# A change to a kernel

A Trainium2 kernel in raw Bass. Each change is traced through the code before it is run; then its result is given, and at the end why.

## The inputs

From the reference program:

~~~python
kernel_name = 'mk_seq_preln_d2_jaxref_r8_5ddeb3'
~~~

The reference program's inputs, by name, type and shape:

~~~text
L0_attn_hidden_states: float32 [2, 1024, 128]
L0_attn_q_w: float32 [128, 128]
L0_attn_k_w: float32 [128, 128]
L0_attn_v_w: float32 [128, 128]
L0_attn_b_w: float32 [128, 4]
L0_attn_qc_w: float32 [128, 1, 4]
L0_attn_kc_w: float32 [128, 1, 4]
L0_attn_vc_w: float32 [128, 1, 4]
L0_attn_fir_w1: float32 [128, 1, 1]
L0_attn_fir_w3: float32 [128, 1, 3]
L0_attn_fir_w7: float32 [128, 1, 7]
L0_attn_fir_w31: float32 [128, 1, 31]
L0_attn_mlp_w1: float32 [224, 128]
L0_attn_mlp_b1: float32 [128]
L0_attn_mlp_w2: float32 [128, 24]
L0_attn_mlp_b2: float32 [24]
L0_attn_gate_log_temp: float32 [4]
L0_attn_onorm_w: float32 [32]
L0_attn_o_w: float32 [128, 128]
L0_ffn_router_w: float32 [8, 128]
L0_ffn_router_b: float32 [8]
L0_ffn_gate_w: float32 [8, 512, 128]
L0_ffn_up_w: float32 [8, 512, 128]
L0_ffn_down_w: float32 [8, 128, 512]
L1_attn_Wq: float32 [128, 128]
L1_attn_bq: float32 [128]
L1_attn_Wk: float32 [128, 128]
L1_attn_bk: float32 [128]
L1_attn_Wv: float32 [128, 128]
L1_attn_bv: float32 [128]
L1_attn_Wo: float32 [128, 128]
L1_attn_bo: float32 [128]
L1_ffn_Wr: float32 [8, 128]
L1_ffn_W1: float32 [8, 128, 512]
L1_ffn_b1: float32 [8, 512]
L1_ffn_Wo: float32 [512, 128]
L1_ffn_bo: float32 [128]
L1_ffn_gamma: float32 [128]
L1_ffn_beta: float32 [128]
~~~

## The kernel

This version passes the check below. Parts that the changes do not touch are left out, as marked.

~~~python
import numpy as np
import concourse.bass as bass
import concourse.mybir as mybir
from concourse.alu_op_type import AluOpType as ALU
F32 = mybir.dt.float32
BF16 = mybir.dt.bfloat16
I32 = mybir.dt.int32
ACT = mybir.ActivationFunctionType
X = mybir.AxisListType.X
P = 128
B, L, D = 2, 1024, 128
T = B * L
NT = T // P
NTB = L // P
BLK = 512
NB = T // BLK
TPB = BLK // P
# ... lines 18 to 34 left out
class Count:
    def __init__(self, nc, name):
        self.sem, self.n = nc.alloc_semaphore(name), 0
    def on(self, instruction, by=1):
        instruction.then_inc(self.sem, by)
        self.n += by
        return self.n
class Core:
    def __init__(self, nc):
# ... lines 44 to 47 left out
        self.psum = nc.alloc_psum_tensor("psum", [P, 8, BLK], F32)
# ... lines 49 to 60 left out
    def keep(self, name, shape, dtype=F32):
        self.mem[name] = self.nc.alloc_sbuf_tensor(name, shape, dtype)
    def sb(self, name, shape, dtype=F32):
        self.mem[name] = self.arena.take(shape, dtype)
        return self.mem[name]
    def load(self, name, source, shape, dtype=F32):
        self.loads.on(self.sp.dma_start(self.sb(name, shape, dtype)[:], source), 16)
def dve_step(c, instruction):
    c.own_dve.on(instruction)
    c.dve.wait_ge(c.own_dve.sem, c.own_dve.n)
def norm_dve(c, x, eps, landed):
    dve, own, k = c.dve, c.own_dve, c.turn
    bn, mv, rs, xn = c.mem["bn"], c.mem["mv"], c.mem["rs"], c.mem["xn"]
    for t in range(NT):
        if t % TPB == 0 and landed:
            dve.wait_ge(*landed[t // TPB])
        own.on(dve.bn_stats(bn[:, t, :], x[:, t, :]))
    dve.wait_ge(own.sem, own.n)
    for t in range(NT):
        own.on(dve.bn_aggr(mv[:, t, :], bn[:, t, :]))
    dve.wait_ge(own.sem, own.n)
# ... lines 82 to 87 left out
def norm_pe(c, banks):
    pe, ps, k, xn, ident = c.pe, c.psum, c.turn, c.mem["xn"], c.mem["ident"]
    for b in range(NB):
        pe.wait_ge(c.sem("n_row"), NT * k + TPB * (b + 1))
        if b >= len(banks):
            pe.wait_ge(c.sem("n_xnt"), NB * k + b - len(banks) + 1)
        for j in range(TPB):
            mm = pe.transpose(ps[:, banks[b % len(banks)], j * P:(j + 1) * P], xn[:, TPB * b + j, :], ident[:])
        mm.then_inc(c.sem("n_turned"), 1)
def norm_act(c, banks, out_at):
    act, ps, k, rs = c.act, c.psum, c.turn, c.mem["rs"]
    act.wait_ge(c.sem("n_var"), k + 1)
    act.activation(rs[:], rs[:], ACT.Sqrt).then_inc(c.sem("n_root"), 1)
    for b in range(NB):
        act.wait_ge(c.sem("n_turned"), NB * k + b + 1)
        act.copy(out_at(b), ps[:, banks[b % len(banks)], :]).then_inc(c.sem("n_xnt"), 1)
# ... lines 104 to 110 left out
def logits_pe(c, name, weights):
    pe, ps, S = c.pe, c.psum, c.sem
    tokens = c.mem["xnT"][:, 0:T].rearrange("p (t q i) -> p t q i", q=4, i=32)
    pe.wait_ge(S("n_xnt"), NB * (c.turn + 1))
    for q in range(4):
        mm = pe.matmul(ps[32 * q:32 * q + 32, 2, :], weights, tokens[:, :, q, :], start=True, stop=True, skip_group_check=True)
    mm.then_inc(S(name + "_lgt"), 1)
def route_pe(c, name, top):
    pe, ps, s, S = c.pe, c.psum, c.mem, c.sem
# ... lines 120 to 125 left out
    step = 2 * TPB
# ... lines 127 to 133 left out
def route_act(c, name):
    c.act.wait_ge(c.sem(name + "_gap"), 1)
    c.act.activation(c.mem["l2"][:], c.mem["l2"][:], ACT.Exp).then_inc(c.sem(name + "_gexp"), 1)
def route_dve(c, name, bias, top):
    s, dve, own, ps, S = c.mem, c.dve, c.own_dve, c.psum, c.sem
# ... lines 139 to 169 left out
    before, total = ps[:, 3, 0:NT * NE], ps[:, 4, 0:NT * NE]
# ... lines 171 to 180 left out
    dve_step(c, dve.tensor_tensor(more[:], count, s["mult"][:].unsqueeze(1).broadcast_to([P, NE, NT]), ALU.is_gt))
# ... lines 182 to 185 left out
    own.on(dve.tensor_tensor(end[:], begin[:], tiles[:], ALU.add))
# ... lines 187 to 190 left out
    for k, mask in enumerate(masks):
        own.on(dve.tensor_tensor(pick2[:, k], row[:], mask[:], ALU.mult))
    dve.wait_ge(own.sem, own.n)
    dve_step(c, dve.tensor_reduce(rowf[:], pick2[:], X, ALU.add))
    dve_step(c, dve.tensor_copy(whole[:, 0], rowf[:]))
    own.on(dve.tensor_scalar(whole[:, 1], whole[:, 0], 7, None, ALU.logical_shift_right))
    dve_step(c, dve.tensor_scalar(whole[:, 0], whole[:, 0], P - 1, None, ALU.bitwise_and))
    own.on(dve.tensor_copy(s["tile_b"][:], whole[:, 1]))
# ... lines 199 to 202 left out
    step = 2 * TPB
# ... lines 204 to 210 left out
    after, owner, expert = s["after"], s["owner"], s["expert"]
# ... lines 212 to 219 left out
    own.on(dve.tensor_scalar(s["source"][:], tok[:], -1.0, 0.0, ALU.add, ALU.max))
# ... lines 221 to 224 left out
def route_pool(c, name, top):
    s, pool, S = c.mem, c.pool, c.sem
    n, step, values = width_of(top), 2 * TPB, s["values"]
# ... lines 228 to 249 left out
def experts_pe(c, name, top, gated):
    pe, ps, m, S = c.pe, c.psum, c.mem, c.sem
# ... lines 252 to 254 left out
    turned, copied, up, again = (S(f"{name}_{w}") for w in ("turned", "copied", "up", "again"))
# ... lines 256 to 258 left out
    pe.wait_ge(S(name + "_weights"), c.weights)
    def turn_x(a):
        pe.wait_ge(landed[a.slot], 16 * (a.turn + 1))
        pe.transpose(ps[:, 6, 0:P], xs[:, a.slot, :], ident[:]).then_inc(turned, 1)
# ... lines 263 to 289 left out
def experts_dve(c, name, top, gated):
    dve, ps, m, S = c.dve, c.psum, c.mem, c.sem
    n, xt, sg, h, y = tiles_of(top), m["e_xt"], m["e_sg"], m["e_h"], m["e_y"]
    stored = [S(f"{name}_stored{k}") for k in range(SLOTS)]
    turned, copied, up, again, acted = (S(f"{name}_{w}") for w in ("turned", "copied", "up", "again", "acted"))
    hidden, down, ready = (S(f"{name}_{w}") for w in ("hidden", "down", "ready"))
    dve.wait_ge(S(name + "_weights"), c.weights)
    def turn_x(a):
        dve.wait_ge(turned, a.t + 1)
# ... lines 299 to 319 left out
def experts_act(c, name, top, gated):
    act, ps, m, S = c.act, c.psum, c.mem, c.sem
# ... lines 322 to 324 left out
    for s in range(n + 2):
# ... lines 326 to 332 left out
        if g.there:
            act.wait_ge(hturned, g.t + 1)
            act.copy(ht[:], ps[:, 4, :]).then_inc(hcopied, 1)
def experts_pool(c, name, top, src, dst):
    pool, m, S = c.pool, c.mem, c.sem
# ... lines 338 to 340 left out
    turned, ready = S(name + "_turned"), S(name + "_ready")
    pool.wait_ge(S(name + "_rows"), 16)
    pool.wait_ge(S(name + "_placed"), 1)
    def gather(t):
        if t >= SLOTS:
            pool.wait_ge(turned, t - SLOTS + 1)
# ... lines 347 to 362 left out
def results_sp(c, name, top, rows):
    for k in range(SLOTS):
        c.sp.wait_ge(c.sem(f"{name}_stored{k}"), 16 * len(range(k, tiles_of(top), SLOTS)))
    for n in range(NB):
        for k in range(top):
            back = rows[k * T:(k + 1) * T].rearrange("(p t) d -> p t d", p=P)[:, n * TPB:(n + 1) * TPB, :]
            c.sp.dma_start(c.mem["e_back"][:, k, n * TPB:(n + 1) * TPB, :], back).then_inc(c.sem(f"{name}_back{n}{k}"), 16)
def sorted_memory(c, w, top, up):
# ... lines 371 to 378 left out
    for name, shape in (("lo", [P, NT, NE]), ("wide", [P, NT, 32]), ("eq", [P, NT, NE]), ("best", [P, NT]),
# ... lines 380 to 388 left out
        c.sb(name, shape)
    for name, shape in (("at_lane", [P, top * NT, P]), ("at_tile", [P, top * NT, n]), ("carry", [P, top * NT, 2, n]),
                        ("values", [P, 2, top * NT]), ("lanes_b", [P, P]), ("tiles_b", [P, n]), ("lane_b", [P, top, NT]),
                        ("tile_b", [P, top, NT])):
        c.sb(name, shape, BF16)
    c.sb("found", [P, 2, n])
    c.sb("source", [P, n], I32)
    c.sb("target", [P, n], I32)
    c.sb("whole", [P, 2, top, NT], I32)
    c.sb("expert", [1, n], I32)
    c.own_pool.on(c.pool.memset(c.mem["ones"][:], 1.0))
    for name in ("scan0", "scan1"):
        c.own_pool.on(c.pool.memset(c.mem[name][:], 0.0))
    c.filled = c.own_pool.n
def ffn0_memory(c, w):
# ... lines 404 to 406 left out
    c.sb("e_down", [P, NE, F])
# ... lines 408 to 412 left out
def ffn0_sp(c, w):
    for name in ("up", "down"):
        c.sp.dma_start(c.mem["e_" + name][:], w["f0_" + name]).then_inc(c.sem("f0_weights"), 16)
    c.weights = 32
    rows_out_sp(c, "f0", 0)
    results_sp(c, "f0", 2, c.rows_y[0])
def ffn0_dve(c, x):
    dve, own = c.dve, c.own_dve
# ... lines 421 to 425 left out
    for n in range(NB):
        for k in range(2):
            dve.wait_ge(c.sem(f"f0_back{n}{k}"), 16)
            for t in range(n * TPB, (n + 1) * TPB):
                own.on(dve.scalar_tensor_tensor(x[:, t, :], c.mem["e_back"][:, k, t, :], c.mem["g"][:, k, t:t + 1], x[:, t, :],
                                                ALU.mult, ALU.add))
            dve.wait_ge(own.sem, own.n)
# ... lines 433 to 449 left out
def ffn1_memory(c, w):
# ... lines 451 to 454 left out
    c.sb("e_down", [P, 1, F])
    c.sb("f1_off", [P, NT])
    c.sb("e_bias", [P, NE, F])
def ffn1_sp(c, w, x, out):
# ... lines 459 to 461 left out
    c.weights = 48
    rows_out_sp(c, "f1", 1)
    results_sp(c, "f1", 1, c.rows_y[1])
    for n in range(NB):
        c.sp.wait_ge(c.sem("f1_done"), n + 1)
        c.sp.dma_start(block_of(out, n), x[:, n * TPB:(n + 1) * TPB, :]).then_inc(c.sem("out"), 16)
    c.sp.wait_ge(c.sem("out"), 16 * NB)
def ffn1_dve(c, x):
    m, dve, own, S = c.mem, c.dve, c.own_dve, c.sem
# ... lines 471 to 479 left out
    for n in range(NB):
        dve.wait_ge(S(f"f1_back{n}0"), 16)
        yb = y[:, n * TPB:(n + 1) * TPB, :]
        dve_step(c, dve.tensor_tensor(yb, yb, back[:, n * TPB:(n + 1) * TPB, :], ALU.add))
        for t in range(n * TPB, (n + 1) * TPB):
            own.on(dve.bn_stats(bn[:, t, :], y[:, t, :]))
        dve.wait_ge(own.sem, own.n)
        for t in range(n * TPB, (n + 1) * TPB):
            own.on(dve.bn_aggr(mv[:, t, :], bn[:, t, :]))
    dve.wait_ge(own.sem, own.n)
# ... lines 490 to 493 left out
    for n in range(NB):
        at = slice(n * TPB, (n + 1) * TPB)
        dve.wait_ge(S("f1_scaled"), n + 1)
        dve_step(c, dve.tensor_tensor(back[:, at, :], back[:, at, :], bc("f1_gamma", TPB), ALU.mult))
        dve.tensor_tensor(x[:, at, :], x[:, at, :], back[:, at, :], ALU.add).then_inc(S("f1_done"), 1)
def ffn1_act(c):
    m, act, S = c.mem, c.act, c.sem
# ... lines 501 to 506 left out
    for t in range(NT):
        z = act.activation(back[:, t, :], y[:, t, :], ACT.Identity, scale=rs[:, t:t + 1], bias=off[:, t:t + 1])
        if t % TPB == TPB - 1:
# ... lines 510 to 529 left out
NH, HD = 16, 8
NG = 4
HG = NH // NG
# ... lines 533 to 543 left out
def attn1_memory(c, w):
# ... lines 545 to 551 left out
    c.sb("a1_part", [P, 4, 3, BLK], BF16)
    c.sb("a1_v", [P, NT, D])
    c.sb("a1_q", [P, NG, HG, L], BF16)
    c.sb("a1_k", [P, NG, HG, L], BF16)
    c.sb("a1_va", [P, NTB, NH, 32])
    c.sb("a1_p", [P, 3 * HG, BLK])
    c.sb("a1_o", [P, B * NG * QH, BLK])
    c.mem["a1_t"] = c.mem["a1_o"][:, 8:16, :].rearrange("p (n k) t -> p n k t", k=2)
    c.sb("a1_mx", [P, 2, HG * 4])
    c.sb("a1_mn", [P, 2, HG * 4])
    c.sb("a1_ms", [P, 3, 32], BF16)
    c.sb("a1_mt", [P, 3, 32], BF16)
    c.sb("a1_rd", [P, 2, NTB, HG])
# ... lines 565 to 570 left out
def attn1_pe(c):
    pe, ps, m, S = c.pe, c.psum, c.mem, c.sem
# ... lines 573 to 587 left out
    def project_v(b):
        pe.wait_ge(S("n_xnt"), NB * c.turn + NB)
        for j in range(TPB):
            mm = pe.matmul(ps[:, 3 + b, j * D:(j + 1) * D], xnT[:, (b * TPB + j) * P:(b * TPB + j + 1) * P],
# ... lines 592 to 595 left out
        k, bank = g % NG, 3 + 2 * (n % 2)
# ... lines 597 to 609 left out
        mm = pe.matmul(ps[:, bank + half, :], q[rows, k, h, (qh * 4 + qt) * P:(qh * 4 + qt + 1) * P],
                       kk[rows, k, h, half * BLK:(half + 1) * BLK], start=True, stop=True)
# ... lines 612 to 635 left out
    def out_turned(n):
# ... lines 637 to 641 left out
        for j in range(NTB):
            mm = pe.transpose(ps[:, 3 + 2 * k + j // TPB, j % TPB * P:(j % TPB + 1) * P],
                              o[:, n * QH + j // TPB, j % TPB * P:(j % TPB + 1) * P], m["ident"][:])
# ... lines 645 to 676 left out
    for b in range(NB):
        pe.wait_ge(S("a1_at"), (b // QH + 1) * NG)
        for j in range(TPB):
            mm = pe.transpose(ps[:, b % 3, j * P:(j + 1) * P], m["xn"][:, b * TPB + j, :], m["ident"][:])
# ... lines 681 to 683 left out
    for b in range(NB):
        pe.wait_ge(S("a1_ct"), b + 1)
        for j in range(TPB):
            mm = pe.matmul(ps[:, 3 + b, j * D:(j + 1) * D], xnT[:, (b * TPB + j) * P:(b * TPB + j + 1) * P],
                           m["a1_wo"][:], start=True, stop=True)
        mm.then_inc(S("a1_out"), 1)
def attn1_dve(c, x):
    dve, own, ps, m, S = c.dve, c.own_dve, c.psum, c.mem, c.sem
# ... lines 692 to 694 left out
    def project(n):
# ... lines 696 to 699 left out
        own.on(dve.scalar_tensor_tensor(t[:, 0, :], ps[:, bank1, :], m["a1_bcol"][:, b1:b1 + 1],
# ... lines 701 to 714 left out
        bank, e = 3 + 2 * (n % 2), 2 * g + qh
# ... lines 716 to 748 left out
    for b in range(NB):
        dve.wait_ge(S("a1_out"), b + 1)
        xb = x[:, b * TPB:(b + 1) * TPB, :]
        own.on(dve.tensor_tensor(xb, xb, ps[:, 3 + b, :].rearrange("p (t d) -> p t d", d=D), ALU.add))
def attn1_act(c):
    act, ps, m, S = c.act, c.psum, c.mem, c.sem
# ... lines 755 to 757 left out
    def leading(n):
# ... lines 759 to 761 left out
        act.copy(m["a1_part"][:, n % 4, 0, :], m["a1_t"][:, n % 4, 0, :]).then_inc(S("a1_h0"), 1)
    def following(n):
# ... lines 764 to 767 left out
        act.copy(m["a1_part"][:, n % 4, 1, :], m["a1_t"][:, n % 4, 1, :]).then_inc(S("a1_h1"), 1)
# ... lines 769 to 775 left out
        for k, bank in enumerate(banks_of(n)):
# ... lines 777 to 779 left out
    def project_v(b):
        act.wait_ge(S("a1_vp"), b + 1)
        act.copy(m["a1_v"][:, b * TPB:(b + 1) * TPB, :], ps[:, 3 + b, :].rearrange("p (t d) -> p t d", d=D)).then_inc(S("a1_v"), 1)
# ... lines 783 to 799 left out
    for u in range(G * U):
        for h in range(HG):
# ... lines 802 to 805 left out
            act.activation(pt[:, (u % 3) * HG + h, :], ps[:, n % 3, :], ACT.Exp, scale=float(HD) ** -0.5).then_inc(S("a1_exp"), 1)
        if u > 1 and u % NTB == 1:
            act.wait_ge(S("a1_pv"), u - 1)
            act.copy(o[:, u // NTB - 1, :], ps[:, 7, :]).then_inc(S("a1_o"), 1)
    act.wait_ge(S("a1_pv"), G * U)
    act.copy(o[:, G * QH - 1, :], ps[:, 7, :]).then_inc(S("a1_o"), 1)
    for b in range(NB):
        act.wait_ge(S("a1_att"), b + 1)
        act.copy(m["xnT"][:, b * BLK:(b + 1) * BLK], ps[:, b % 3, :]).then_inc(S("a1_ct"), 1)
def pool_step(c, instruction):
    c.own_pool.on(instruction)
    c.pool.wait_ge(c.own_pool.sem, c.own_pool.n)
def attn1_pool(c, x):
    pool, own, m, S = c.pool, c.own_pool, c.mem, c.sem
# ... lines 820 to 846 left out
    def values(st):
# ... lines 848 to 850 left out
        at = slice(k * HG * HD, (k + 1) * HG * HD)
        pool.tensor_tensor(va[:, :, k * HG:(k + 1) * HG, 0:HD],
                           v[:, b * NTB:(b + 1) * NTB, at].rearrange("p t (h d) -> p t h d", d=HD),
                           m["a1_bv"][:, at].rearrange("p (h d) -> p h d", d=HD).unsqueeze(1).broadcast_to([P, NTB, HG, HD]),
# ... lines 855 to 886 left out
def attn1_sp(c):
    nc, sp, m, S = c.nc, c.sp, c.mem, c.sem
# ... lines 889 to 903 left out
    def load(what, base, k, at, to, sem):
        sp.dma_start((q, kk)[what][base:base + KR, k, :, to],
                     scr[what][k * HG:(k + 1) * HG, :, :, at].rearrange("h d r t -> (d r) h t")).then_inc(S(sem), 16)
# ... lines 907 to 953 left out
            group(0, g, f"a1_two{g}")
    for qh in range(2):
        sp.wait_ge(S(f"a1_mrow{qh}"), 16 * G)
def attn1(c, w, x):
    attn1_sp(c)
    attn1_pe(c)
    attn1_act(c)
    attn1_dve(c, x)
    attn1_pool(c, x)
def attn1_layout(a, out):
    swap = np.arange(D).reshape(-1, 2)[:, ::-1].reshape(-1)
    for n in ("q", "k"):
        out[f"a1_w{n}"] = a[f"L1_attn_W{n}"].T
        out[f"a1_w{n}s"] = a[f"L1_attn_W{n}"][swap].T
    out["a1_wv"] = a["L1_attn_Wv"].T
    out["a1_wo"] = a["L1_attn_Wo"].T
    bq, bk = a["L1_attn_bq"], a["L1_attn_bk"]
    out["a1_bcol"] = np.stack([bq, bq[swap], bk, bk[swap]], 1)
    out["a1_bv"], out["a1_bo"] = a["L1_attn_bv"], a["L1_attn_bo"]
    f = np.float32
    inv = (f(1.0) / f(10000.0) ** (np.arange(0, HD, 2, dtype=f) / f(HD))).astype(f)
    ang = np.repeat(np.arange(L, dtype=f)[:, None] * inv[None, :], 2, axis=1).T
    sign = np.where(np.arange(HD) % 2 == 0, f(-1), f(1))[:, None]
    out["a1_cos"] = np.tile(np.cos(ang), (NH, 1)).astype(f)
    out["a1_sin"] = np.tile(np.sin(ang) * sign, (NH, 1)).astype(f)
H0, DK = 4, 32
CH = 32
NCH = L // CH
S6 = 6
PAD = 32
GR = NCH // 4
QT, KTOK, AT, TT, VBTOK, KBTOK = range(6)
EYE, WT, QS = 0, 1, 2
W_, SUO = (0, 5), ((1, 2), (3, 4))
ORD = (0, 2, 1, 3)
HID = {0: 6, 2: 7, 1: 0, 3: 5}
SUMS = {0: 6, 2: 7, 1: 1, 3: 2}
LOGIT = 6
WB = (3, 4, 7)
TB = (6, 4)
BRANCH = (5, 1, 2, 3, 4)
NU = len(BRANCH)
MS = (1, 2, 0, 5)
OUT = (6, 3, 4, 7)
BS, BU, BO = (slice(k * CH, (k + 1) * CH) for k in range(3))
FIRS = ((1, 0, 1), (2, 1, 2), (3, 3, 8))
UNITS = ((5,), (1, 2), (3, 0))
HEADS = [slice(32 * h, 32 * h + 32) for h in range(H0)]
def attn0_memory(c, w):
    for n, shape in (("w3", [D, 3, D]), ("bw", [D, D]), ("w1x", [D, D]), ("w1s", [P, D]), ("w2", [D, 24]),
                     ("b1", [D, 1]), ("tapc", [D, 2, 4]), ("ow", [D, D]), ("onorm", [D, 1]), ("fw1", [D, 1]), ("fw", [P, 44]),
                     ("heads", [P, P]), ("sel", [P, S6, 32]), ("strict", [P, CH]), ("incl", [P, CH]), ("diag", [P, CH])):
        c.load("a0_" + n, w["a0_" + n], shape)
    c.load("a0_b2", w["a0_b2"].partition_broadcast(P), [P, 24])
    c.load("a0_temp", w["a0_temp"].partition_broadcast(P), [P, H0])
    c.load("a0_eye", w["a0_eye"].partition_broadcast(P), [P, CH * CH])
    c.sb("a0_wf", [D, 4, D])
    c.sb("a0_wfir", [P, 44, 32])
    c.sb("a0_eps", [P, 2])
    c.sb("a0_tt", [P, 3, H0])
    c.sb("a0_lo", [P, NT, 24])
# ... lines 1015 to 1021 stand in the diff
    m["bt"] = a.take([P, T])
    m["asub"] = m["bt"].rearrange("p (b i j) -> p b i j", b=B, i=CH)
    ttf = a.take([P, B * CH * CH])
    m["tt"] = ttf.rearrange("p (b i j) -> p b i j", b=B, i=CH)
    m["taps"] = ttf[:, 0:4 * D].rearrange("p (j d) -> p j d", j=4)
    c.loads.on(c.sp.dma_start(ttf[:, 0:4 * D], w["a0_taps"].partition_broadcast(P)), 16)
    opf = a.take([P, NCH * B * 6 * CH])
    m["op"] = opf.rearrange("p (n b o i) -> p n b o i", b=B, o=6, i=CH)
    m["tmp"] = opf[:, 0:NB * 4 * BLK].rearrange("p (j s t) -> p j s t", j=NB, s=4)
    nz = 2 * B * (L + 3)
    m["z2"] = opf[:, 0:nz].rearrange("p (s b t) -> p s b t", s=2, b=B)
    m["csum"] = opf[:, nz:nz + 4 * BLK].rearrange("p (k s t) -> p k s t", k=2, s=2)
    brf = a.take([P, S6 * T])
    m["br"] = brf.rearrange("p (s t) -> p s t", s=S6)
    m["kk"] = m["br"][:, 0:3, :]
    m["am"] = brf[:, 3 * T:4 * T].rearrange("p (b i n) -> p b i n", b=B, i=CH)
    m["part"] = a.take([P, NB, BLK])
    sqf = a.take([P, 2 * BLK])
    m["sq"] = sqf.rearrange("p (k t) -> p k t", k=2)
    m["kbuf"] = sqf[:, 0:6 * P].rearrange("p (b s t) -> p b s t", b=2, s=3)
    m["xp"] = m["xnT"][:, 0:B * (L + 3)].rearrange("p (b t) -> p b t", b=B)
    m["xnd"] = m["xn"][:].rearrange("p t d -> p (t d)")
    m["ab"] = m["a0_eye"][:].rearrange("p (k t) -> p k t", k=2)
    m["sbuf"] = a.take([P, 2, B, 3, CH])
    m["st"] = a.take([P, B, CH])
    m["uh"] = a.take([P, B, CH])
    end = a.top
    a.top = begin
    m["stt"] = a.take([P, NB, BLK])
    m["sqb"] = a.take([P, 2, BLK])
    m["fu"] = a.take([P, T])
    m["hg"] = a.take([P, T])
    m["expand"] = a.take([P, S6, D])
    m["fw1row"] = a.take([P, D])
    m["spread"] = a.take([P, S6, D], BF16)
    m["spread0"] = a.take([P, 3, D], BF16)
    m["rest0"] = a.take([P, D])
    m["ident_b"] = a.take([P, P], BF16)
    m["parts"] = a.take([P, NT, 3, 24], BF16)
    m["rest"] = a.take([P, NT, 24])
    m["turned"] = a.take([P, NB, BLK], BF16)
# ... lines 1063 to 1065 left out
def block_sl(n):
    return slice(n * BLK, (n + 1) * BLK)
def key_query(n):
    return 1 - n // NB, block_sl(n % NB)
def attn0_sp(c):
    sp, m, S = c.sp, c.mem, c.sem
# ... lines 1072 to 1081 left out
def attn0_pool(c):
    pool, m, S = c.pool, c.mem, c.sem
    v4, kk, op, br, tmp, stt, fu, w1s = (m[n] for n in ("v4", "kk", "op", "br", "tmp", "stt", "fu", "a0_w1s"))
# ... lines 1085 to 1100 left out
    ex, rest, parts = m["expand"][0:72], m["rest0"][0:72], m["spread0"][0:72]
# ... lines 1102 to 1107 left out
    pool_step(c, pool.tensor_copy(parts[:, 0, :], rest))
    pool_step(c, pool.tensor_tensor(rest, rest, parts[:, 0, :], ALU.subtract))
    pool_step(c, pool.tensor_copy(parts[:, 1, :], rest))
    pool.tensor_tensor(parts[:, 2, :], rest, parts[:, 1, :], ALU.subtract).then_inc(S("a0_tables"), 1)
    pool.wait_ge(S("a0_tables"), 1)
    for j in (0, 1):
        n = ORD[j]
        pool.wait_ge(S("a0_hc"), j + 1)
        pool.tensor_tensor(stt[:, n, :], stt[:, n, :], m["part"][:, n, :], ALU.add).then_inc(S("a0_hfull"), 1)
    for j in (0, 1):
        n = ORD[j]
# ... lines 1119 to 1123 left out
    for j in (0, 1):
        t, to = tmp[:, j], fu[:, block_sl(ORD[j])]
        for u in range(1, NU):
            pool.wait_ge(S("a0_mul"), j * NU + u + 1)
            add = pool.tensor_tensor(to, to, t[:, u - 1, :], ALU.add)
            if u < NU - 1:
# ... lines 1130 to 1132 left out
    for j in (2, 3):
        t = tmp[:, j]
        pool.wait_ge(S("a0_mul"), j * NU + 4)
        pool.tensor_tensor(t[:, 1, :], t[:, 1, :], t[:, 2, :], ALU.add).then_inc(S("a0_sum"), 1)
        if j == 2:
            pool.wait_ge(S("a0_mul"), j * NU + 5)
            pool.wait_ge(S("a0_sum"), 1)
            pool.tensor_tensor(t[:, 1, :], t[:, 1, :], t[:, 3, :], ALU.add).then_inc(S("a0_sum"), 1)
def attn0_dve(c, x):
    dve, own, ps, m, S = c.dve, c.own_dve, c.psum, c.mem, c.sem
# ... lines 1143 to 1176 left out
    own.on(dve.tensor_tensor(xnd, br[:, 5, :], bt[:], ALU.mult))
    for n in range(2 * NB):
        s, sl = key_query(n)
        dve.wait_ge(S("a0_rn"), n + 1)
        dve.tensor_tensor(kk[:, s, sl], kk[:, s, sl], ps[:, n, :], ALU.mult).then_inc(S("a0_qk"), 1)
        if s == 1:
            dve.wait_ge(S("a0_qk"), n + 1)
            own.on(dve.tensor_tensor(kk[:, 2, sl], kk[:, 1, sl], bt[:, sl], ALU.mult))
    dve.wait_ge(own.sem, own.n)
    dve.wait_ge(S("a0_qk"), 2 * NB)
    for b in range(B):
        for g in range(GR):
# ... lines 1189 to 1191 left out
            own.on(dve.tensor_tensor(am[:, b, :, 4 * g:4 * g + 4].rearrange("p i n -> p n i"), prods[:, :, 1, :],
# ... lines 1193 to 1199 left out
        dve.wait_ge(own.sem, own.n)
# ... lines 1201 to 1209 left out
    for i in range(1, CH):
# ... lines 1211 to 1214 left out
        m["a0_solve"].append(own.n)
# ... lines 1216 to 1221 left out
        bank = SUO[n % 2]
# ... lines 1223 to 1240 left out
    stt, sqb, fu, part, tmp, lo, mh = (m[n] for n in ("stt", "sqb", "fu", "part", "tmp", "a0_lo", "a0_m"))
    def logits(e):
        at = slice(8 * e, 8 * e + 8)
        lh = lo[:, at, :]
        lo6 = lh.rearrange("p t (h s) -> p (t h) s", h=H0)
        lo4 = lh.rearrange("p t (h s) -> p t h s", h=H0)
        mx = mh[:, 32 * e:32 * e + 32]
        dve.wait_ge(S("a0_logit"), e + 1)
        dve_step(c, dve.tensor_tensor(lh, ps[:, LOGIT, e * 192:e * 192 + 192].rearrange("p (t k) -> p t k", k=24),
                                      m["a0_b2"][:].unsqueeze(1).broadcast_to([P, 8, 24]), ALU.add))
        dve.wait_ge(S("a0_temperature"), 3)
        dve_step(c, dve.tensor_tensor(lo4, lo4, g2.unsqueeze(1).unsqueeze(3).broadcast_to([P, 8, H0, S6]), ALU.mult))
        dve_step(c, dve.tensor_reduce(mx, lo6, X, ALU.max))
        dve.tensor_tensor(lo6, lo6, mx.unsqueeze(2).broadcast_to([P, 32, S6]), ALU.subtract).then_inc(S("a0_lm"), 1)
    def weights(e):
        lo6 = lo[:, 8 * e:8 * e + 8, :].rearrange("p t (h s) -> p (t h) s", h=H0)
        mx = mh[:, 32 * e:32 * e + 32]
        dve.wait_ge(S("a0_lexp"), e + 1)
        dve_step(c, dve.tensor_reduce(mx, lo6, X, ALU.add))
        dve_step(c, dve.reciprocal(mx, mx))
        dve_step(c, dve.tensor_tensor(lo6, lo6, mx.unsqueeze(2).broadcast_to([P, 32, S6]), ALU.mult))
        at = slice(8 * e, 8 * e + 8)
        whole, rest, parts = lo[:, at, :], m["rest"][:, at, :], m["parts"][:, at]
        dve_step(c, dve.tensor_copy(parts[:, :, 0, :], whole))
        dve_step(c, dve.tensor_tensor(rest, whole, parts[:, :, 0, :], ALU.subtract))
        dve_step(c, dve.tensor_copy(parts[:, :, 1, :], rest))
        dve.tensor_tensor(parts[:, :, 2, :], rest, parts[:, :, 1, :], ALU.subtract).then_inc(S("a0_wts"), 1)
    logits(0)
    dve.wait_ge(S("a0_oc"), B * NCH)
    for j in (2, 3):
        n = ORD[j]
        dve.wait_ge(S("a0_stat"), 20 + j + 1)
        dve.tensor_tensor(stt[:, n, :], ps[:, SUMS[n], :], part[:, n, :], ALU.add).then_inc(S("a0_full"), 1)
    weights(0)
    for j in (2, 3):
        n = ORD[j]
        dve.wait_ge(S("a0_full"), j - 1)
# ... lines 1278 to 1290 stand in the diff
            if u == 2 and j >= 2:
                dve.wait_ge(S("a0_mul"), k)
                dve.tensor_tensor(fu[:, sl], fu[:, sl], t[:, 0, :], ALU.add).then_inc(S("a0_half"), 1)
            if u == 2 and j == 3:
                dve.wait_ge(S("a0_sum"), 2)
                first = block_sl(ORD[2])
                dve.tensor_tensor(fu[:, first], fu[:, first], tmp[:, 2, 1, :], ALU.add).then_inc(S("a0_fu"), 1)
    dve.wait_ge(S("a0_half"), 2)
    dve.wait_ge(S("a0_mul"), NB * NU)
# ... lines 1300 to 1315 stand in the diff
    norm_act(c, (6, 7), lambda b: xp[:, b // 2, 3 + b % 2 * BLK:3 + b % 2 * BLK + BLK])
    act.wait_ge(c.loads.sem, c.loads.n)
    for n in range(NB):
        b, t0, sl, base = n // 2, n % 2 * BLK, block_sl(n), 4 * (n % 2)
        for s in (1, 2):
            act.wait_ge(S("a0_kv"), 2 * n + s)
            act.copy(z2[:, s - 1, b, 3 + t0:3 + t0 + BLK], ps[:, base + s, :]).then_inc(S("a0_z2"), 1)
        act.wait_ge(S("a0_q"), n + 1)
        act.activation(kk[:, 0, sl], ps[:, base, :], ACT.Silu)
        act.wait_ge(S("a0_b"), n + 1)
        act.activation(bt[:, sl], ps[:, base + 3, :], ACT.Tanh, scale=0.5)
        act.wait_ge(S("a0_conv"), 8 * n + 8)
        own.on(act.activation(kk[:, 1, sl], csum[:, n % 2, 0, :], ACT.Silu))
        act.activation(br[:, 5, sl], csum[:, n % 2, 1, :], ACT.Silu).then_inc(S("a0_conv_out"), 1)
    for n in range(2 * NB):
        s, sl = key_query(n)
        if n == 0:
            act.wait_ge(own.sem, own.n)
        if n >= 2:
            act.wait_ge(S("a0_ss"), n - 1)
        act.activation(sq[:, n % 2, :], kk[:, s, sl], ACT.Square).then_inc(S("a0_sq"), 1)
    act.wait_ge(S("a0_ss"), 2 * NB)
    for n in range(2 * NB):
        own.on(act.activation(ps[:, n, :], ps[:, n, :], ACT.Ln, bias=m["a0_eps"][:, 0:1]))
    act.wait_ge(own.sem, own.n)
    for n in range(2 * NB):
        act.activation(ps[:, n, :], ps[:, n, :], ACT.Exp, scale=-0.5).then_inc(S("a0_rn"), 1)
    g0 = m["a0_tt"][:, 0, :]
    act.wait_ge(S("a0_g0"), 1)
    act.activation(g0, g0, ACT.Exp).then_inc(S("a0_softplus"), 1)
    act.wait_ge(S("a0_qk"), 2 * NB)
    for n in range(B * GR):
        act.wait_ge(S("a0_ap"), n + 1)
        act.copy(kbuf[:, n % 2], kk[:, :, n * P:(n + 1) * P]).then_inc(S("a0_kbuf"), 1)
    act.wait_ge(S("a0_softplus"), 1)
    act.activation(g0, g0, ACT.Ln, bias=1.0).then_inc(S("a0_softplus"), 1)
# ... lines 1352 to 1354 left out
    act.wait_ge(S("a0_asub"), B)
    act.wait_ge(S("a0_eyed"), 1)
    def moments(k, s, n):
        if k >= 2:
            act.wait_ge(S("a0_stat"), k - 1)
        act.activation(ab[:, k % 2, :], br[:, s, block_sl(n)], ACT.Abs)
        act.activation(sq[:, k % 2, :], br[:, s, block_sl(n)], ACT.Square).then_inc(S("a0_mom"), 1)
    k = 0
    for n in range(NB + 1):
        for i, (s, _, _) in enumerate(FIRS):
            if i == 2:
                act.wait_ge(S("a0_f1"), 1)
            for s0 in UNITS[i] if n else ():
                if s0 != 5 and s0 != 0:
                    act.wait_ge(S("a0_fir"), 3 * (n - 1) + s0)
                moments(k, s0, n - 1)
                k += 1
            if n < NB:
                act.wait_ge(S("a0_firm"), n * 3 + i + 1)
                act.copy(br[:, s, block_sl(n)], ps[:, 5 + (n * 3 + i) % 3, :]).then_inc(S("a0_fir"), 1)
        if n:
            act.wait_ge(S("a0_stat"), k)
            act.copy(m["part"][:, n - 1, :], ps[:, n - 1, :]).then_inc(S("a0_part"), 1)
    sbuf, op = m["sbuf"], m["op"]
    def begin_chunk(n):
        if n >= 2:
            act.wait_ge(S("a0_u"), (n - 1) * B)
        act.copy(sbuf[:, n % 2, :, QS, :], op[:, n, :, QT, :])
        act.wait_ge(S("a0_w"), n + 1)
        act.mul(sbuf[:, n % 2, :, WT, :], ps[:, W_[n % 2], 0:B * CH].rearrange("p (b i) -> p b i", b=B), -1.0).then_inc(S("a0_wn"), 1)
    sqb, stt, hg, lo, fu = (m[n] for n in ("sqb", "stt", "hg", "a0_lo", "fu"))
    def piece(n, buffer, begin, end):
        at = br[:, 4, n * BLK + begin:n * BLK + end]
        act.activation(ab[:, buffer, begin:end], at, ACT.Abs)
        return act.activation(sq[:, buffer, begin:end], at, ACT.Square)
    def square_of_sum(n, buffer):
        return act.activation(sqb[96:128, buffer, :], stt[0:32, n, :], ACT.Square, scale=float(DK) ** -0.5)
    def weight_rows(j):
        act.wait_ge(S("a0_turned"), j + 1)
        act.copy(m["turned"][0:72, j, :], ps[0:72, TB[j % 2], :]).then_inc(S("a0_rows"), 1)
    def warm(k, function):
        act.activation(m["a0_warm"][:, k:k + 1], m["a0_one"][:], function)
    def beside(n):
        if n == 9:
            act.wait_ge(S("a0_oc"), B * 8)
            act.wait_ge(S("a0_stat"), 20)
            piece(0, 0, 0, 256)
        if n == 11:
            piece(2, 1, 0, 256)
        if n == 17:
            act.wait_ge(S("a0_oc"), B * 16)
            piece(0, 0, 256, 512).then_inc(S("a0_mom"), 1)
        if n == 18:
            piece(2, 1, 256, 512).then_inc(S("a0_mom"), 1)
        if n == 20:
            act.wait_ge(S("a0_stat"), 21)
            act.copy(stt[:, 0, :], ps[:, SUMS[0], :]).then_inc(S("a0_hc"), 1)
        if n == 21:
            act.wait_ge(S("a0_stat"), 22)
            act.copy(stt[:, 2, :], ps[:, SUMS[2], :]).then_inc(S("a0_hc"), 1)
        if n == 22:
            act.wait_ge(S("a0_hfull"), 1)
            square_of_sum(0, 0).then_inc(S("a0_hmsq"), 1)
        if n == 23:
            act.wait_ge(S("a0_hfull"), 2)
            square_of_sum(2, 1).then_inc(S("a0_hmsq"), 1)
        if n == 24:
            warm(0, ACT.Sqrt)
        if n == 25:
            act.wait_ge(S("a0_oc"), B * 24)
            piece(1, 0, 0, 256)
        if n == 26:
            act.wait_ge(S("a0_hst"), 1)
            act.activation(stt[64:128, 0, :], stt[64:128, 0, :], ACT.Sqrt).then_inc(S("a0_hdev"), 1)
        if n == 27:
            act.wait_ge(S("a0_hst"), 2)
            act.activation(stt[64:128, 2, :], stt[64:128, 2, :], ACT.Sqrt).then_inc(S("a0_hdev"), 1)
        if n == 28:
            warm(1, ACT.Gelu)
        if n == 29:
            piece(3, 1, 0, 256)
        if n == 30:
            act.wait_ge(S("a0_hid"), 1)
            act.activation(hg[:, block_sl(0)], ps[:, HID[0], :], ACT.Gelu, bias=m["a0_b1"][:, 0:1]).then_inc(S("a0_ge"), 1)
            act.wait_ge(S("a0_oc"), B * 28)
            piece(1, 0, 256, 384)
        if n == 31:
            act.wait_ge(S("a0_hid"), 2)
            act.activation(hg[:, block_sl(2)], ps[:, HID[2], :], ACT.Gelu, bias=m["a0_b1"][:, 0:1]).then_inc(S("a0_ge"), 1)
            piece(3, 1, 256, 384)
    act.wait_ge(S("a0_ones"), 1)
    act.wait_ge(S("a0_begun"), 1)
    for n in range(NCH):
        begin_chunk(n)
        beside(n)
    act.wait_ge(S("a0_oc"), B * NCH)
    piece(1, 0, 384, 512).then_inc(S("a0_mom"), 1)
    piece(3, 1, 384, 512).then_inc(S("a0_mom"), 1)
    warm(2, ACT.Exp)
    act.wait_ge(S("a0_lm"), 1)
    act.activation(lo[:, 0:8, :], lo[:, 0:8, :], ACT.Exp).then_inc(S("a0_lexp"), 1)
    for j in (2, 3):
        act.wait_ge(S("a0_full"), j - 1)
        square_of_sum(ORD[j], j - 2).then_inc(S("a0_msq"), 1)
    weight_rows(0)
    weight_rows(1)
    warm(3, ACT.Sqrt)
    for j in (2, 3):
        n = ORD[j]
        act.wait_ge(S("a0_st"), j - 1)
        act.activation(stt[64:128, n, :], stt[64:128, n, :], ACT.Sqrt).then_inc(S("a0_dev"), 1)
    warm(4, ACT.Gelu)
    for j in (2, 3):
        n = ORD[j]
        act.wait_ge(S("a0_hid"), j + 1)
        act.activation(hg[:, block_sl(n)], ps[:, HID[n], :], ACT.Gelu, bias=m["a0_b1"][:, 0:1]).then_inc(S("a0_ge"), 1)
    warm(5, ACT.Exp)
    act.wait_ge(S("a0_lm"), 2)
    act.activation(lo[:, 8:16, :], lo[:, 8:16, :], ACT.Exp).then_inc(S("a0_lexp"), 1)
    weight_rows(2)
    weight_rows(3)
    warm(6, ACT.Ln)
    def squared(j):
# ... lines 1478 to 1495 stand in the diff
    norm_pe(c, (6, 7))
    pe.wait_ge(c.loads.sem, c.loads.n)
    pe.wait_ge(S("n_xnt"), NB)
    pe.wait_ge(S("a0_wf"), 1)
    for n in range(NB):
        b, t0, base = n // 2, n % 2 * BLK, 4 * (n % 2)
        if n >= 2:
            pe.wait_ge(S("a0_conv_out"), n - 1)
        here = xp[:, b, 3 + t0:3 + t0 + BLK]
        for s in (1, 2):
            pe.matmul(ps[:, base + s, :], m["a0_w3"][:, s, :], here, start=True, stop=True).then_inc(S("a0_kv"), 1)
        for j in range(4):
            mm = pe.matmul(ps[:, base, :], m["a0_wf"][:, j, :], xp[:, b, t0 + j:t0 + j + BLK], start=j == 0, stop=j == 3)
        mm.then_inc(S("a0_q"), 1)
        pe.matmul(ps[:, base + 3, :], m["a0_bw"][:], here, start=True, stop=True).then_inc(S("a0_b"), 1)
    for n in range(2 * NB):
        pe.wait_ge(S("a0_sq"), n + 1)
        pe.matmul(ps[:, n, :], m["a0_heads"][:], sq[:, n % 2, :], start=True, stop=True).then_inc(S("a0_ss"), 1)
    pe.sem_inc(S("a0_ap"), 2)
    pe.wait_ge(S("a0_qk"), 2 * NB)
    for n in range(B * GR):
        par = n % 2
        pe.wait_ge(S("a0_kbuf"), n + 1)
        if n >= 2:
            pe.wait_ge(S("a0_am"), n - 1)
        prods = ps[:, 2 * par, 0:8 * CH].rearrange("p (n o i) -> p n o i", o=2, i=CH)
        for cc in range(4):
            for hs in HEADS:
                cs = slice(cc * CH, (cc + 1) * CH)
                mm = pe.matmul(prods[hs, cc], kbuf[hs, par, 1, cs], kbuf[hs, par, 0:3:2, cs],
                               start=True, stop=True, skip_group_check=True)
        mm.then_inc(S("a0_ap"), 1)
    def statistics(k, s, n, start, stop):
        pe.wait_ge(S("a0_mom"), k + 1)
        for q, moving in enumerate((br[:, s, block_sl(n)], ab[:, k % 2, :], sq[:, k % 2, :], sq[:, k % 2, :])):
            mm = pe.matmul(ps[32 * q:32 * q + 32, SUMS[n] if s == 4 else n, :], m["a0_sel"][:, s, :], moving,
# ... lines 1532 to 1565 left out
    stt, hg, lo, fu = m["stt"], m["hg"], m["a0_lo"], m["fu"]
    def inner(n, begin, end):
        at = xp[:, n // 2, 3 + n % 2 * BLK + begin:3 + n % 2 * BLK + end]
        pe.matmul(ps[:, HID[n], begin:end], m["a0_w1x"][:], at, start=begin == 0, stop=False, skip_group_check=True)
    def inner_stats(n, begin, end):
        return pe.matmul(ps[:, HID[n], begin:end], m["a0_w1s"][:], stt[:, n, begin:end], start=False, stop=True, skip_group_check=True)
    def beside(n):
# ... lines 1573 to 1578 left out
        if n == 22:
            pe.wait_ge(S("a0_hc"), 1)
            inner(0, 0, 256)
        if n == 23:
            inner(0, 256, 512)
        if n == 24:
            pe.wait_ge(S("a0_hc"), 2)
            inner(2, 0, 256)
        if n == 25:
            inner(2, 256, 512)
# ... lines 1589 to 1608 left out
            keep_busy(BLK)
        pe.wait_ge(S("a0_solved"), b + 1)
    for b in range(B):
        make_w(0, b)
    for b in range(B):
        make_u(0, b)
    for n in range(NCH):
        bank = SUO[n % 2]
        pe.wait_ge(S("a0_wn"), n + 1)
        for b in range(B):
            if n:
                pe.wait_ge(S("a0_sc"), (n - 1) * B + b + 1)
            for hs in HEADS:
                mm = pe.matmul(ps[hs, bank[b], 0:3 * CH], st[hs, b, :], sbuf[hs, n % 2, b, :, :],
                               start=False, stop=False, skip_group_check=True)
            mm.then_inc(S("a0_u"), 1)
        if n < NCH - 1:
            make_w(n + 1, 0)
        for b in range(B):
            pe.wait_ge(S("a0_uh"), n * B + b + 1)
            so = ps[:, bank[b], 0:3 * CH].rearrange("p (o i) -> p o i", o=3)[:, 0:3:2, :]
            for hs in HEADS:
                mm = pe.matmul(so[hs], uh[hs, b, :], op[hs, n, b, KTOK:AT + 1, :],
                               start=False, stop=True, skip_group_check=True)
            mm.then_inc(S("a0_s"), 1)
        if n < NCH - 1:
            make_w(n + 1, 1)
            for b in range(B):
                make_u(n + 1, b)
            beside(n)
    def gate_logits(j, e):
        pe.wait_ge(S("a0_ge"), j + 1)
        for t in range(TPB):
            at = (j * TPB + t) * 24
            mm = pe.matmul(ps[:, LOGIT, at:at + 24], hg[:, ORD[j] * BLK + t * P:ORD[j] * BLK + (t + 1) * P], m["a0_w2"][:],
                           start=True, stop=True, skip_group_check=True)
        if e is not None:
            mm.then_inc(S("a0_logit"), 1)
    def turned(j):
        for t in range(TPB):
            mm = pe.matmul(ps[0:72, TB[j % 2], t * P:(t + 1) * P], m["parts"][:, j * TPB + t].rearrange("p q k -> p (q k)"),
                           m["ident_b"][:], start=True, stop=True, skip_group_check=True)
        mm.then_inc(S("a0_turned"), 1)
# ... lines 1652 to 1659 stand in the diff
        if u == 0:
            for q in range(3):
                mm = pe.matmul(ps[:, WB[k % 3], :], m["spread0"][0:72, q, :], rows, start=False, stop=q == 2, skip_group_check=True)
        mm.then_inc(S("a0_wt"), 1)
    def hold(bank, times):
        for _ in range(times):
            pe.matmul(ps[:, bank, :], zeros[:, 0:P], zeros[:, 0:1].broadcast_to([P, BLK]), start=True, stop=True)
# ... lines 1667 to 1679 stand in the diff
    pe.wait_ge(S("a0_tables"), 1)
    for k in range(3):
        expanded(k)
    for j in (2, 3):
        pe.wait_ge(S("a0_dev"), j - 1)
# ... lines 1685 to 1714 stand in the diff
    attn0_dve(c, x)
    attn0_act(c)
    attn0_pe(c)
def attn0_layout(a, out):
    f = np.float32
    g = lambda n: a["L0_attn_" + n]
    out["a0_w3"] = np.stack([g("q_w"), g("k_w"), g("v_w")], 1)
    out["a0_taps"] = g("qc_w")[:, 0, :].T.reshape(-1)
    out["a0_tapc"] = np.stack([g("kc_w")[:, 0, :], g("vc_w")[:, 0, :]], 1)
    out["a0_bw"] = np.repeat(g("b_w"), DK, axis=1)
    w1 = g("mlp_w1")
    out["a0_w1x"] = w1[:D]
    stat = w1[D:].reshape(H0 * S6, 4, D)
    w1s = np.zeros((P, D), f)
    for q, k in enumerate((0, 2, 3, 1)):
        w1s[32 * q:32 * q + 24] = stat[:, k]
    out["a0_w1s"] = w1s
    out["a0_w2"], out["a0_b1"], out["a0_b2"] = g("mlp_w2"), g("mlp_b1")[:, None], g("mlp_b2")
    out["a0_temp"], out["a0_ow"] = g("gate_log_temp"), g("o_w")
    out["a0_onorm"] = np.tile(g("onorm_w"), H0)[:, None]
    out["a0_fw1"] = g("fir_w1")[:, 0, :]
    cols = []
    for n, groups in (("fir_w3", 1), ("fir_w7", 2), ("fir_w31", 8)):
        wt = g(n)[:, 0, ::-1]
        wt = np.concatenate([wt, np.zeros((D, 4 * groups - wt.shape[1]), f)], 1)
        cols.append(wt.reshape(H0, DK, groups, 4).transpose(3, 1, 2, 0).reshape(P, groups * H0))
    out["a0_fw"] = np.concatenate(cols, 1)
    head = np.arange(P) // DK
    out["a0_heads"] = (head[:, None] == head[None, :]).astype(f)
    sel = np.zeros((P, S6, 32), f)
    for s in range(S6):
        sel[np.arange(P), s, head * S6 + s] = 1
    out["a0_sel"] = sel
    expand = np.zeros((72, S6, P), f)
    for s in range(S6):
        for part in range(3):
            expand[24 * part + head * S6 + s, s, np.arange(P)] = 1
# ... lines 1752 to 1792 left out
def block_of(dram, n):
    return dram.rearrange("(t p) d -> p t d", p=P)[:, n * TPB:(n + 1) * TPB, :]
def program(nc, w, x_in, out):
# ... lines 1796 to 1798 left out
    for n in range(NB):
        c.sp.dma_start(x[:, n * TPB:(n + 1) * TPB, :], block_of(x_in, n)).then_inc(c.sem(f"x{n}"), 16)
# ... lines 1801 to 1832 left out
~~~

## The check

Each version is built for the chip and then run in the instruction-level simulator with its race detector on. The run must end, and the outputs must be finite and agree with the reference within bounds. A version can fail by a data race, a semaphore race, a deadlock, NaN or inf, wrong values, a read of memory that it has not written, or a refusal by the build. The simulator fills memory that was never written with NaN and refuses most reads of bytes that still belong to an earlier tile. The race detector takes semaphore waits and drains, with what follows from them, as order. Queue order serves between TensorE's matmuls and transposes, except in the row-tile case below; on another engine it does not order a compute instruction's write after an earlier compute instruction's read, whatever the distance. It also counts as data races, when nothing orders them, two engines on one PSUM bank and 32-partition quadrant, reads included; two matmuls from different row tiles of one tiling mode into one bank and quadrant; and two Pool instructions in which different Q7 cores both read or both write the same 16 partitions, the cores being counted from each operand's start partition. A wait on an engine's compute instruction covers its earlier compute instructions. Most reads of SBUF or PSUM bytes last written under another tensor's name are refused, padding included.

## Change 1, to the kernel above

~~~diff
--- before.py
+++ after.py
@@ -1015,7 +1015,7 @@
     c.sb("a0_m", [P, NT * H0])
     c.sb("a0_zero", [P, P])
     c.sb("a0_one", [P, 1])
-    c.sb("a0_warm", [P, 8])
+    c.sb("a0_warm", [P, 9])
     a, m = c.arena, c.mem
     begin = a.top
     m["v4"] = a.take([P, H0 * B * (PAD + L)]).rearrange("p (g b t) -> p g b t", g=H0, b=B)
@@ -1278,13 +1278,26 @@
         dve.wait_ge(S("a0_msq"), j - 1)
         dve_step(c, dve.tensor_tensor(stt[96:128, n, :], stt[96:128, n, :], sqb[96:128, j - 2, :], ALU.subtract))
         dve.tensor_scalar(stt[96:128, n, :], stt[96:128, n, :], 0.0, None, ALU.max).then_inc(S("a0_st"), 1)
+    def scaled(j):
+        at = block_sl(ORD[j])
+        dve.wait_ge(S("a0_rr"), j + 1)
+        dve.scalar_tensor_tensor(fu[:, at], fu[:, at], m["a0_onorm"][:, 0:1], ps[:, MS[j], :],
+                                 ALU.mult, ALU.mult).then_inc(S("a0_scaled"), 1)
+    def add_out(j):
+        n = ORD[j]
+        dve.wait_ge(S("a0_out"), j + 1)
+        xb = x[:, n * TPB:(n + 1) * TPB, :]
+        own.on(dve.tensor_tensor(xb, xb, ps[:, OUT[j], :].rearrange("p (t d) -> p t d", d=D), ALU.add))
     for j in range(NB):
         sl, t = block_sl(ORD[j]), tmp[:, j]
-        if j == 2:
-            logits(1)
-            weights(1)
         for u, s in enumerate(BRANCH):
             k = j * NU + u
+            if k == 6:
+                logits(1)
+            if k == 7:
+                weights(1)
+            if k in (16, 18):
+                scaled((k - 16) // 2)
             dve.wait_ge(S("a0_wt"), k + 1)
             to = fu[:, sl] if u == 0 else t[:, u - 1, :]
             dve.tensor_tensor(to, br[:, s, sl], ps[:, WB[k % 3], :], ALU.mult).then_inc(S("a0_mul"), 1)
@@ -1300,16 +1313,12 @@
     dve_step(c, dve.tensor_tensor(fu[:, sl], fu[:, sl], t[:, 3, :], ALU.add))
     dve.wait_ge(S("a0_sum"), 3)
     dve.tensor_tensor(fu[:, sl], fu[:, sl], t[:, 1, :], ALU.add).then_inc(S("a0_fu"), 1)
-    for j in range(NB):
-        sl = block_sl(ORD[j])
-        dve.wait_ge(S("a0_rr"), j + 1)
-        dve.scalar_tensor_tensor(fu[:, sl], fu[:, sl], m["a0_onorm"][:, 0:1], ps[:, MS[j], :],
-                                 ALU.mult, ALU.mult).then_inc(S("a0_scaled"), 1)
-    for j in range(NB):
-        n = ORD[j]
-        dve.wait_ge(S("a0_out"), j + 1)
-        xb = x[:, n * TPB:(n + 1) * TPB, :]
-        own.on(dve.tensor_tensor(xb, xb, ps[:, OUT[j], :].rearrange("p (t d) -> p t d", d=D), ALU.add))
+    scaled(2)
+    add_out(0)
+    add_out(1)
+    scaled(3)
+    add_out(2)
+    add_out(3)
 def attn0_act(c):
     act, own, ps, m, S = c.act, c.own_act, c.psum, c.mem, c.sem
     xp, z2, csum, kk, bt, br, sq, kbuf, ab = (m[n] for n in ("xp", "z2", "csum", "kk", "bt", "br", "sq", "kbuf", "ab"))
@@ -1478,18 +1487,31 @@
         if j < 2:
             act.wait_ge(S("a0_hfu"), j + 1)
         else:
+            act.wait_ge(S("a0_ms"), j - 1)
             act.wait_ge(S("a0_fu"), j - 1)
-            act.wait_ge(S("a0_ms"), j - 1)
         act.activation(sq[:, j % 2, :], fu[:, block_sl(ORD[j])], ACT.Square).then_inc(S("a0_fu2"), 1)
     def logged(j):
         act.wait_ge(S("a0_ms"), j + 1)
         own.on(act.activation(ps[:, MS[j], :], ps[:, MS[j], :], ACT.Ln, bias=m["a0_eps"][:, 1:2], scale=1.0 / DK))
-    for j in range(NB):
-        squared(j)
-        logged(j)
+    def rooted(j):
+        act.activation(ps[:, MS[j], :], ps[:, MS[j], :], ACT.Exp, scale=-0.5).then_inc(S("a0_rr"), 1)
+    squared(0)
+    squared(1)
+    logged(0)
+    logged(1)
     act.wait_ge(own.sem, own.n)
-    for j in range(NB):
-        act.activation(ps[:, MS[j], :], ps[:, MS[j], :], ACT.Exp, scale=-0.5).then_inc(S("a0_rr"), 1)
+    rooted(0)
+    rooted(1)
+    warm(7, ACT.Ln)
+    squared(2)
+    logged(2)
+    act.wait_ge(own.sem, own.n)
+    rooted(2)
+    warm(8, ACT.Ln)
+    squared(3)
+    logged(3)
+    act.wait_ge(own.sem, own.n)
+    rooted(3)
 def attn0_pe(c):
     pe, ps, m, S = c.pe, c.psum, c.mem, c.sem
     xp, kk, br, sq, ab, kbuf, v4 = (m[n] for n in ("xp", "kk", "br", "sq", "ab", "kbuf", "v4"))
@@ -1652,8 +1674,8 @@
     def expanded(k):
         j, u = k // NU, k % NU
         rows = m["turned"][0:72, j, :]
-        if u == 0 and j % 2 == 0:
-            pe.wait_ge(S("a0_rows"), j + 2)
+        if u == 0:
+            pe.wait_ge(S("a0_rows"), j + 1)
         if k >= 3:
             pe.wait_ge(S("a0_mul"), k - 2)
         mm = pe.matmul(ps[:, WB[k % 3], :], m["spread"][0:72, BRANCH[u], :], rows, start=True, stop=u > 0, skip_group_check=True)
@@ -1667,13 +1689,20 @@
     def mean_square(j):
         pe.wait_ge(S("a0_fu2"), j + 1)
         pe.matmul(ps[:, MS[j], :], m["a0_heads"][:], sq[:, j % 2, :], start=True, stop=True).then_inc(S("a0_ms"), 1)
+    def out(j):
+        pe.wait_ge(S("a0_scaled"), j + 1)
+        pe.wait_ge(S("a0_mul"), min(NB * NU - 2 + j, NB * NU))
+        for t in range(TPB):
+            at = ORD[j] * BLK + t * P
+            mm = pe.matmul(ps[:, OUT[j], t * D:(t + 1) * D], fu[:, at:at + P], m["a0_ow"][:], start=True, stop=True)
+        mm.then_inc(S("a0_out"), 1)
     gate_logits(0, None)
+    gate_logits(1, 0)
     inner(1, 0, BLK)
-    inner(3, 0, BLK)
-    gate_logits(1, 0)
     pe.wait_ge(S("a0_oc"), B * NCH)
     statistics(22, 4, 1, True, True)
     statistics(23, 4, 3, True, True)
+    inner(3, 0, BLK)
     pe.wait_ge(S("a0_wts"), 1)
     turned(0)
     turned(1)
@@ -1685,30 +1714,26 @@
         inner_stats(ORD[j], 0, BLK).then_inc(S("a0_hid"), 1)
     for k in range(3, 6):
         expanded(k)
-        hold(2, 2)
     gate_logits(2, None)
     gate_logits(3, 1)
     for k in range(6, 10):
         expanded(k)
-        hold(2, 2)
+        hold(2, 1)
     pe.wait_ge(S("a0_wts"), 2)
     turned(2)
     turned(3)
     for k in range(10, 20):
         expanded(k)
-        hold(6, 2)
-        if k == 13:
+        hold(6, 1)
+        if k == 12:
             mean_square(0)
-        if k == 17:
             mean_square(1)
+    out(0)
     mean_square(2)
+    out(1)
     mean_square(3)
-    for j in range(NB):
-        pe.wait_ge(S("a0_scaled"), j + 1)
-        for t in range(TPB):
-            at = ORD[j] * BLK + t * P
-            mm = pe.matmul(ps[:, OUT[j], t * D:(t + 1) * D], fu[:, at:at + P], m["a0_ow"][:], start=True, stop=True)
-        mm.then_inc(S("a0_out"), 1)
+    out(2)
+    out(3)
 def attn0(c, w, x):
     attn0_pool(c)
     attn0_sp(c)
~~~

### Trace

**Step 1. The diff, hunk by hunk.**
- `a0_warm` grows from 8 to 9 columns.
- DVE: `scaled` and `add_out` become functions. `logits(1)` moves to k=6, `weights(1)` to k=7, and `scaled(0)`/`scaled(1)` to k=16/18. Touched, among others: `a0_mul`, `a0_wts`, `a0_rr`, `a0_scaled`, banks 6, 1, 2, 3, 4 and 7.
- DVE tail: the order is `scaled(2)`, `add_out(0)`, `add_out(1)`, `scaled(3)`, `add_out(2)`, `add_out(3)`.
- ACT: `squared` swaps two waits. Square, Ln and Exp are split per block, with `warm(7)` and `warm(8)`.
- PE `expanded`: the wait `a0_rows >= j+2` on even j becomes `a0_rows >= j+1` at every u=0.
- PE: `out(j)` is new and waits on `a0_mul`. `gate_logits(1,0)` moves up, `inner(3)` moves down.
- PE: fewer `hold`s, both mean squares come at k=12, and the `out` calls are interleaved with `mean_square(2)`/`(3)`.

**Step 2. `a0_warm`.** `warm(8)` writes column 8 of a 9-column tile, so it is in bounds. The growth is 4 bytes per partition.

**Step 3. Moved `inner` and `gate_logits`.** `gate_logits(1, 0)` waits for `a0_ge` ≥ 2 and writes bank 6, columns 96 to 191. `inner(3)` writes bank `HID[3]` = 5. The last W chunk (n=31) used bank 5, and PE passed `a0_wn` ≥ 32 in the chunk loop, so ACT had finished reading it. Statistics 22 and 23 write banks 1 and 2 after `a0_oc`. These moves are ordered.

**Step 4. `expanded`, first trips.** `turned(0)` writes `TB[0]` = bank 6 and `turned(1)` writes `TB[1]` = bank 4, partitions 0 to 71. ACT reads each with `act.copy(m["turned"][0:72, j, :], ps[0:72, TB[j % 2], :]).then_inc(S("a0_rows"), 1)`. `a0_rows` = 1 therefore means bank 6 is read, and 2 means bank 4 is read.
- k=0: j=0, u=0. The wait is now `a0_rows` ≥ 1, and the target is `WB[0]` = bank 3.
- k=1: u=1, so there is no `a0_rows` wait. k < 3, so there is no `a0_mul` wait. The target is `WB[1]` = bank 4, all 128 partitions, `start=True`.

Does anything else hold k=1 behind ACT's second copy? The old wait at k=0 asked for 2 and covered it. Between `turned(1)` and k=1 there remain `pe.wait_ge(S("a0_tables"), 1)` and `a0_rows` ≥ 1. Pool raises `a0_tables` before its `a0_hc` work, and the printed code gives it no link to ACT's later `weight_rows(1)`. PE's queue order places k=1 after `turned(1)`, but says nothing about ACT's read. Nothing therefore orders the write of bank 4, quadrants 0 to 2, after ACT's copy of the same bytes. Besides the overwrite, the Trainium skill's PSUM page says two engines on one bank and quadrant at once is a collision.

**Step 5. Same wait, third block.** k=10 has j=2, u=0 and waits `a0_rows` ≥ 3 and `a0_mul` ≥ 8. It writes `WB[10 % 3]` = bank 4. `turned(3)` has just filled bank 4, and ACT's copy of it is `a0_rows` = 4. This is the same gap. k=5 needs row 2, and the new wait ≥ 2 supplies it. k=15 waits ≥ 4, which serves its rows.

**Step 6. `turned(3)` against the DVE product at k=7.** Before `turned(3)`, PE has run `expanded(9)`, with `a0_mul` ≥ 7, and waited `a0_wts` ≥ 2. The product of k=7 reads `WB[7 % 3]` = bank 4 and makes `a0_mul` 8. Formerly `weights(1)` ran at j == 2, after all ten products had been issued on DVE ahead of it. Now it runs ahead of k=7, so `a0_wts` = 2 comes before that product. PE can put `turned(3)` into bank 4 while DVE reads it, or before DVE reads it. This is a second unordered pair, able to spoil values too.

**Step 7. Cycles.** At k=6 DVE waits for logits 2. PE issues `gate_logits(3, 1)` after `expanded(5)`, which needs `a0_mul` ≥ 3 and `a0_rows` ≥ 2, so that is reachable. `weights(1)` at k=7 needs ACT's second Exp, whose earlier waits are the two `a0_hid` and `weight_rows(1)`, all earlier on PE. At k=12 PE needs `a0_fu2` 1 and 2, hence Pool's sums over products 1 to 10. DVE can reach those from `a0_wt` up to 12 without waiting for `a0_rr`. At k=16 DVE waits for `a0_rr` 1. Both mean squares are already issued at k=12, and no wait circles back. For `squared(2)`, `a0_fu` 1 comes at k=17, after `scaled(0)`. The graph closes without deadlock.

**Step 8. `out(j)`.** The `a0_mul` waits are 18, 19, 20, 20.
- `out(0)` uses bank 6, last used by PE holds. ACT's read of `turned(2)` there is covered by `a0_rows` ≥ 3.
- `out(1)` uses bank 3, where k=18 is read by product 19.
- `out(2)` uses bank 4, where k=19 is product 20.
- `out(3)` uses bank 7, where k=17 is product 18.

Each wait covers its bank. In `scaled`, `a0_rr` = j+1 follows ACT's Square of the same `fu` block through `a0_ms`, so the in-place write to `fu` is ordered as well.

**Step 9. Weighing.** At least three bank-4 pairs lack an order: `expanded(1)` against ACT's `weight_rows(1)`, `turned(3)` against DVE's k=7 product, and `expanded(10)` against `weight_rows(3)`. The first is met earliest, and its missing order holds on every schedule, whatever the timing. Wrong values could follow from the second pair, but the race detector should report before any comparison. The forecast is a data race on PSUM bank 4.

Verdict before the run: it fails with a data race (chance of passing: 3 in 100).

### Result

The version failed with a data race.

~~~text
PsumBankConflict: PSUM bank conflict (core 0): PE WRITE(psum) and the earlier Activation READ(psum) both use PSUM bank 4, partitions 0-31, and nothing orders them: the earlier instruction is Activation instruction #227 and engine PE is only synchronized with Activation instructions through #226.
Prior Instruction I-1396 : ACT TensorCopy wait:S[a0_turned]>=2 out=[dt.bfloat16@arena_set+30022:[[92400, 72], [1, 512]]] in=[dt.float32@psum_set+2048:[[4096, 72], [1, 512]]]  update:S[a0_rows]++1
Current Instruction I-3372 :  PE Matmult out=[dt.float32@psum_set+2048:[[4096, 128], [1, 512]]] in=[dt.bfloat16@arena_set+29510:[[92400, 72], [1, 512]], dt.bfloat16@arena_set+26182:[[92400, 72], [1, 128]]] start_tensor_calc=True stop_tensor_calc=True tile_size=(128, 128) tile_position=(0, 0)  update:S[a0_wt]++1
~~~

## Trying a fix

Step 4 found it: instruction #227 is ACT's `weight_rows(1)` copy, the PE Matmult is `expanded(1)` on bank 4, and `a0_rows` ≥ 1 covers only #226. Block 1 needs count 2. Steps 5 and 6 need count 4 at k=10 and `a0_mul` ≥ 8 before `turned(3)`.

~~~diff
--- before.py
+++ after.py
@@ -1677,4 +1677,6 @@
         if u == 0:
             pe.wait_ge(S("a0_rows"), j + 1)
+        if k in (1, 10):
+            pe.wait_ge(S("a0_rows"), j + 2)
         if k >= 3:
             pe.wait_ge(S("a0_mul"), k - 2)
@@ -1722,4 +1724,5 @@
     pe.wait_ge(S("a0_wts"), 2)
     turned(2)
+    pe.wait_ge(S("a0_mul"), 8)
     turned(3)
     for k in range(10, 20):
~~~

Counts 2 and 4 put `expanded(1)` and `expanded(10)` behind ACT's bank 4 copies; count 8 puts `turned(3)` behind the k=7 product. Nothing circles: ACT copies row block 1 straight after `turned(1)`, and DVE's eighth product needs only `a0_wt` 8 and `weights(1)`, both supplied before PE waits. The first try of `expanded(0)` on one row block stays. The risk left is a hidden fault in the reordered tail or in left-out lines. Chance of passing: 88 in 100.

The patched version passed the check.

The pass confirms that the patched program is ordered and correct in the simulator; it was not run on a chip. The patch cures the named pair and adds the order that steps 5 and 6 found missing, though no run tested those two waits alone. `expanded(0)` still starts on the first copy. What the three waits take away are overlaps on bank 4 that were faults, among them `expanded(1)` with the second copy, `expanded(10)` with the fourth, and `turned(3)` with the k=7 product. At k=10 the wait for count 4 is the one that stood there before the change, so the earlier start stays only at `expanded(0)`.

## Why change 1 failed

Before the change, one wait at k=0, `a0_rows` ≥ `j + 2`, protected the bank for k=1 as well, and at j=2 it did the same for k=10. For `turned(3)`, the protection was that `weights(1)` came after all ten products of the first two blocks on DVE.

The rule comes from the check and the Trainium skill's PSUM page: two engines on one bank and quadrant at once raise `PSUM_COLLISION`, and reads can return wrong data. The matmul could also overwrite rows not yet copied, so a chip run can be harmed.

The trace in hindsight. The forecast was right, and for the right cause. Step 4 decided it.

Step 7 has a false statement: the second Exp's "earlier waits are the two `a0_hid` and `weight_rows(1)`, all earlier on PE". ACT also waits on `a0_full` and `a0_st`, and on `a0_lm` ≥ 2, all raised by DVE. They come before k=7 on DVE, so the no-deadlock finding stands. Step 1 is also inexact where it says that Square, Ln and Exp are split per block: blocks 0 and 1 still go through them as a pair, and only blocks 2 and 3 go one by one. Nothing in the forecast rests on this.

The result settles step 4. Steps 5 and 6 name pairs that the failing run did not reach; the patched version orders both, so no run shows them failing. Its pass agrees with steps 7 and 8 about cycles and the `out` banks in the simulator.

To carry over. When one wait covering two copies out of PSUM is split into one wait per copy, check every later writer of each copied bank, not just the readers of the copied rows. When work moves ahead of a product on another engine, recheck which reads its semaphore used to cover.
